# A change to a kernel

A Trainium2 kernel in raw Bass. Each change is traced through the code before it is run; then its result is given, and at the end why.

## The inputs

From the reference program:

~~~python
kernel_name = 'mk_gps_d1_gnn_r8_3be802'
~~~

The reference program's inputs, by name, type and shape:

~~~text
x: float32 [1250, 1024]
src: int32 [41250]
dst: int32 [41250]
L0_gnn_rms_w: float32 [1024]
L0_gnn_W_down: float32 [1024, 256]
L0_gnn_Wl: float32 [256, 256]
L0_gnn_Wr: float32 [256, 256]
L0_gnn_att: float32 [4, 64]
L0_gnn_W_up: float32 [256, 1024]
L0_mix_W_q: float32 [1024, 1024]
L0_mix_W_k: float32 [1024, 1024]
L0_mix_W_v: float32 [1024, 1024]
L0_ffn_gate_w: float32 [2, 1024]
L0_ffn_w1: float32 [2, 1024, 512]
L0_ffn_b1: float32 [2, 512]
L0_ffn_w2: float32 [2, 512, 1024]
L0_ffn_b2: float32 [2, 1024]
L0_ffn_sw1: float32 [1024, 512]
L0_ffn_sb1: float32 [512]
L0_ffn_sw2: float32 [512, 1024]
L0_ffn_sb2: float32 [1024]
~~~

## The kernel

This version passes the check below. Parts that the changes do not touch are left out, as marked.

~~~python
import numpy as np
import concourse.bass as bass
from concourse import mybir
from contextlib import ExitStack
f32, i32, bf16 = mybir.dt.float32, mybir.dt.int32, mybir.dt.bfloat16
ALU = mybir.AluOpType
ACT = mybir.ActivationFunctionType
AXX = mybir.AxisListType.X
N, D, HID, H, E = 1250, 1024, 256, 4, 41250
DH = HID // H
PR, T = 125, 10
NB, BR = 5, 250
KD = D // 128
# ... lines 14 to 16 left out
QC = -(-(BLOCKS + N) // 128)
SLOTS = QC + T - 1
# ... lines 19 to 23 left out
XLW, XRW = HID + H, HID + 2 * H
SUMW = HID + 2 * H + 1
RING = 4
MIX_STEPS = QC - 1
# ... lines 28 to 31 left out
RH_CUTS = (0, 9, 19, 29, QC - 2)
HOTS, EARLY = 14, 6
# ... lines 34 to 39 stand in the diff
assert E == BLOCKS * G == PR * EP == ROWS * ROW and EP % G == 0 and QC == NB * KD + 2
class Steps:
    def __init__(self, eng, sem):
        self.eng, self.sem, self.done, self.turn = eng, sem, 0, 0
# ... lines 44 to 46 left out
    def wait(self):
        self.eng.wait_ge(self.sem, self.turn + self.done)
    def link(self, ins):
        self.add(ins)
        self.wait()
def gps_layer(nc, x, src, dst, rms_w, W_down, Wl, Wr, att, W_up, W_q, W_k, W_v,
# ... lines 53 to 63 left out
    with ExitStack() as ctx:
        sb = lambda name, shape, dt=f32: ctx.enter_context(nc.sbuf_tensor(name, shape, dt))
        sem = lambda name: ctx.enter_context(nc.semaphore(name))
        WT = sb("WT", [128, 3 * KD * D])
        arena = sb("arena", [128, RING * G * XLW + G * HID])
        blk = sb("blk", [128, 6500])
        wraw = sb("wraw", [128, 2, D])
        wt = WT[:, :].rearrange("p (w k e) -> p w k e", w=3, k=KD)
        w1e = WT[:, 8192:16384].rearrange("p (e k h) -> p e k h", e=2, k=KD)
        w2e = WT[:, 16384:24576].rearrange("p (e k d) -> p e k d", e=2, k=4)
# ... lines 74 to 84 left out
        rms8 = third(5160, 128)[0:KD]
        stepS, wrapS = third(5584, 128), third(5712, 128)
        ids, fneg = third(5840, QC + 1), third(5884, 2 * QC).rearrange("p (a q) -> p a q", a=2)
        shiftA, shiftB, before = (third(7632 + PR * i, PR)[0:PR] for i in range(3))
# ... lines 89 to 100 left out
        stepR = first_w(5820, 640)[0:PR].bitcast(bf16).rearrange("p (t r) -> p t r", t=T)
# ... lines 102 to 111 left out
        RH = arena[:, 0:QC * SUMW].rearrange("p (q w) -> p q w", q=QC)
        acc = blk[0:PR, 0:T * SUMW].rearrange("p (t w) -> p t w", t=T)
        XL2 = blk[0:PR, T * SUMW:T * (SUMW + XLW)].rearrange("p (t w) -> p t w", t=T)
        diff = sb("diff", [128, 128])
        ident = sb("ident", [128, 128])
        ones = sb("ones", [128, 128])
        onesb = sb("onesb", [PR, 128], bf16)
# ... lines 119 to 122 left out
        ix = sb("ix", [PR, 16, 11])
# ... lines 124 to 131 left out
        lin = sb("lin", [PR, 5, 2, H])
        es = sb("es", [PR, 2, T, H])
        esel = sb("esel", [PR, T, H])
        TAB = sb("TAB", [128, QC, 2 * G], i32)
        XR = sb("XR", [128, RING, XRW])
        pen = sb("pen", [128, RING, G])
        sc = sb("sc", [128, RING, G, H])
        mx = sb("mx", [128, H])
        oo = sb("oo", [128, 2, HID])
# ... lines 141 to 146 stand in the diff
        left, carry = misc[0:1, 805:805 + 2 * HQ + 1], misc[0:HQ, 975:979]
        stepL, stepR_, joined = (misc[0:1, 1000 + 168 * i:1000 + 168 * i + 2 * HQ + i // 2] for i in range(3))
        FW, SM = (misc[0:HQ, a:a + 256].rearrange("p (k r) -> p k r", k=2) for a in (1505, 1761))
        cbc = misc[0:PR, :].rearrange("p (e d) -> p e d", e=2)
# ... lines 151 to 154 left out
        rq = sb("rq", [PR, T])
# ... lines 156 to 166 left out
        flat = lambda t: t.rearrange("p a b -> p (a b)")
        gT = arena[:, 4 * D:4 * D + 2 * N].rearrange("p (k r) -> p k r", k=2)
        rows = lambda a, n: arena[0:PR, a:a + n * D].rearrange("p (t d) -> p t d", t=n)
        qrow, xin, x2r = rows(0, 2), rows(2 * D, 2), rows(10692, 2)
# ... lines 171 to 177 stand in the diff
        hrow = [qrow[:, i, 0:512] for i in range(2)]
        shT = [blk[:, 2000 + 500 * i:2500 + 500 * i].rearrange("p (c r) -> p c r", c=4) for i in range(2)]
        src_sb = flat(oo[0:PR, :, :])[:, 0:EP].bitcast(i32)
        dst_sb = misc[0:PR, 1000:1000 + EP].bitcast(i32)
        slot_c = misc[0:1, ROWS:ROWS + SLOTS * (T - 1)].rearrange("p (s t) -> p s t", t=T - 1)
        hitA, hitB = (flat(XR[0:PR, :, :])[:, 420 * i:420 * i + 420].bitcast(bf16).rearrange("p (t q) -> p t q", t=T)
# ... lines 184 to 189 left out
        b2r = [flat(TAB[0:3, :, :])[:, 0:512].bitcast(f32), flat(oo[0:3, :, :])]
        gbc = blk[0:PR, 5250:5250 + D]
        ps = [ctx.enter_context(nc.psum_tensor(f"ps{i}", [128, 512], f32)) for i in range(8)]
# ... lines 193 to 202 stand in the diff
        lr_act = sem("lr_act"); wlin_ready = sem("wlin_ready"); lin_dve = sem("lin_dve"); tabs_ready = sem("tabs_ready")
# ... lines 204 to 208 left out
        scores = sem("scores"); exps = sem("exps"); mul_act = sem("mul_act"); part_sums = sem("part_sums"); sums = sem("sums"); o_ready = sem("o_ready")
# ... lines 210 to 212 left out
        q_stored = [sem("q_stored0"), sem("q_stored1")]; ssq_sum = sem("ssq_sum"); nq_act = sem("nq_act")
        ngm_ready = sem("ngm_ready"); ids_dve = sem("ids_dve"); ids_pe = sem("ids_pe"); seg_dve = sem("seg_dve"); seg_pe = sem("seg_pe")
        shift_ready = sem("shift_ready"); factor_act = sem("factor_act")
# ... lines 216 to 223 stand in the diff
        x2_dve = sem("x2_dve"); x2_stored = [sem(f"x2_stored{i}") for i in range(2)]
# ... lines 225 to 236 left out
        def mix_groups(u):
# ... lines 238 to 243 stand in the diff
            return nc.s_assert_within(tile * (QC - 1) + s, 0, T * QC - 1, skip_runtime_bounds_check_because=
                                      "tile t takes the slots from (its first chunk) + t up to (the next tile's) + t")
# ... lines 246 to 249 left out
        def _(sp):
            for s in o_stored:
                sp.sem_inc(s)
# ... lines 253 to 255 left out
            sp.dma_start(rms8, rms_w.rearrange("(k p) -> k p", p=128)).then_inc(ld_small, 16)
# ... lines 257 to 315 left out
            def store_sums(q):
                sp.wait_ge(o_ready, 2 + q + 1)
# ... lines 318 to 329 left out
            for u in range(QC - 2):
# ... lines 331 to 334 left out
                if u == KD:
                    for e, bias in enumerate((b1[0], b1[1], sb1)):
                        sp.dma_start(b1s[:, 4 * e:4 * e + 4], bias.rearrange("(k p) -> p k", p=128), allow_slow_non_contiguous=True).then_inc(ff_small, 16)
# ... lines 338 to 345 left out
                            load_xb(T + t + 2)
# ... lines 347 to 353 stand in the diff
                load_sums(i)
# ... lines 355 to 358 left out
            for h in range(2):
                for e, bias in enumerate((b2[0], b2[1], sb2)):
                    sp.dma_start(b2r[h][e:e + 1, :], bias[512 * h:512 * h + 512].rearrange("(a d) -> a d", a=1)).then_inc(b2_here, 16)
# ... lines 362 to 365 left out
            sp.dma_start(wraw[:, :, :], W_up.rearrange("(k p) d -> p k d", p=128)).then_inc(ff_w, 16)
            for e in range(2):
                sp.dma_start(w1e[:, e], w1[e].rearrange("(k p) h -> p k h", p=128)).then_inc(ff_w, 16)
            def load_row_tile(t):
                rows = slice(PR * t, PR * t + PR)
# ... lines 371 to 382 stand in the diff
            sp.dma_start(inv[:, :], inv_d.rearrange("(p i) a -> p (i a)", p=PR)).then_inc(inv_here, 16)
        @block.gpsimd
        def _(pool):
# ... lines 386 to 393 left out
            pool.wait_ge(index_ready, 1)
# ... lines 395 to 399 left out
            for q in range(QC):
# ... lines 401 to 411 left out
                g.indirect_dma_start(XR[:, r, :], None, xr_tab[:, :],
                                     bass.IndirectOffsetOnAxis(nidx[:, q:q + 1], 0)).then_inc(xl_here[r], 16)
# ... lines 414 to 419 stand in the diff
            def store_z(t):
                pool.wait_ge(z_dve, t + 1)
                g.dma_start(z_d[PR * t:PR * t + PR, :], x1r[t % 5]).then_inc(z_stored[t % 5], 16)
# ... lines 423 to 437 left out
            def sorted_rows(table, to, i, done):
                g.indirect_dma_start(to, None, table[:, :], bass.IndirectOffsetOnAxis(inv[:, i:i + 1], 0),
                                     bounds_check=N - 1, oob_is_err=False).then_inc(done, 16)
# ... lines 441 to 474 left out
        def _(act):
            for s in (o_ready, o_ready):
                act.sem_inc(s)
# ... lines 478 to 484 left out
            def deviation(b):
                act.wait_ge(var_ready, b + 1)
                a.activation(vr[:, b, 1], vr[:, b, 0], ACT.Sqrt).then_inc(std_ready, 1)
            def normalise(b):
                act.wait_ge(norm_ready, b + 1)
                for k in range(2):
                    if b:
                        act.wait_ge(xT_pe, 4 * b - 2 + 2 * k)
                    a.activation(wraw[0:PR, k, :], x_all[:, 2 * b + k, :], ACT.Identity, scale=vr[:, b, 2, k, 0:1],
                                 bias=nmr[:, b, k:k + 1]).then_inc(xn_ready, 1)
# ... lines 495 to 499 left out
            def copy_hidden(b):
                act.wait_ge(lr_pe, 2 * b)
                act.wait_ge(hT_pe, b + 1)
                a.copy(hTb, ps[4][:, 0:2 * BR].rearrange("p (k r) -> p k r", k=2)).then_inc(hT_act, 1)
# ... lines 504 to 509 left out
            act.wait_ge(dv, 1)
# ... lines 511 to 514 left out
            for b in range(NB):
                more = b < NB - 1
# ... lines 517 to 531 left out
            act.wait_ge(index_ready, 1)
# ... lines 533 to 546 left out
            def take_sum(q):
                act.wait_ge(sums, q + 1)
                if q < QC - 2:
                    act.wait_ge(o_stored[q % 2], 1 + 16 * (q // 2))
                    to = oo[:, q % 2, :]
                else:
                    to = RH[:, q, 0:HID]
                a.copy(to, ps[5 + q % 2][:, 0:HID]).then_inc(o_ready, 1)
            def key(n):
                t, h, bank = n // 4, n % 4, ps[n % 3][0:PR, :]
# ... lines 557 to 560 left out
                a.activation(bank, bank, ACT.Square, accum_out=ssk[:, t, h:h + 1]).then_inc(kq_act, 1)
            def query(n):
                t, h, bank = (n - 4 * T) // 2, n % 2, ps[n % 3][0:PR, :]
# ... lines 564 to 567 left out
                a.activation(bank, bank, ACT.Square, accum_out=ssq[:, t, h:h + 1]).then_inc(kq_act, 1)
# ... lines 569 to 575 left out
            for u in range(QC):
# ... lines 577 to 587 left out
                if u < KD:
# ... lines 589 to 611 stand in the diff
            def copy_T(t):
                act.wait_ge(xT2_pe, t + 1)
                a.copy(x2T[:, 0:4, PR * (t % 2):PR * (t % 2) + PR],
                       ps[2][:, 0:4 * PR].rearrange("p (k r) -> p k r", k=4)).then_inc(xT2_act, 1)
# ... lines 616 to 626 stand in the diff
                for c in range(3):
                    hidden(b, c)
                if more:
# ... lines 630 to 636 left out
            def sorted_T(i):
# ... lines 638 to 640 left out
                a.copy(sx2T[i % 2][:, 0:4, :], ps[2][:, 0:4 * PR].rearrange("p (k r) -> p k r", k=4)).then_inc(sT_act, 1)
            def sorted_hidden(i):
# ... lines 643 to 645 left out
                a.copy(hrow[i % 2], ps[4 + i % 2][0:PR, :]).then_inc(sh_act, 1)
# ... lines 647 to 666 left out
        def _(dve):
            for s in (slot_dve, slot_dve, slot_dve):
                dve.sem_inc(s)
# ... lines 670 to 685 left out
            for k in range(RK):
                at.link(TS(passed_row[:, k, :], nrow[0:RP, :], rows_f[:, k, ROW - 1:ROW], None, ALU.is_gt))
                STT(in_row[:, k, :], nrow[0:RP, :], rows_f[:, k, 0:1], passed_row[:, k, :], ALU.is_gt, ALU.subtract).then_inc(rows_marked, 1)
# ... lines 689 to 692 left out
            def row_stats(b):
# ... lines 694 to 697 left out
                at.wait()
                for k in range(2):
                    at.add(v.bn_aggr(mv[:, b, k, :], row(st[:, b, k])))
                at.wait()
# ... lines 702 to 705 left out
            def row_factors(b):
# ... lines 707 to 709 left out
                STT(nmr[:, b, :], mv[:, b, :, 0], -1.0, vr[:, b, 2, :, 0], ALU.mult, ALU.mult).then_inc(norm_ready, 1)
            heads_view = lambda ap: ap.rearrange("p t (h d) -> p t h d", h=H)
            all_t = lambda ap: ap[:, None, :].to_broadcast([PR, 2, HID])
            def linear(b):
# ... lines 714 to 719 left out
                dve.wait_ge(dv, at.turn + at.done)
                dve.sem_inc(lin_dve)
            def tables(b):
# ... lines 723 to 725 left out
                dve.sem_inc(tabs_ready)
                at.link(TT(tx, xr[:, :, 0:HID], xl[:, :, 0:HID], ALU.add))
                at.add(TT(lin[:, 3], xl[:, :, HID:], xr[:, :, HID:HID + H], ALU.add))
                at.link(STT(tx, tx, 0.0, all_t(att8[0:PR]), ALU.max, ALU.mult))
# ... lines 730 to 744 stand in the diff
                last = TS(wd[:, k, :], wd[:, k, :], rmsw[:, k:k + 1], None, ALU.mult)
            last.then_inc(wd_ready, 1)
            TS(att2[:, :], att8[:, :], NEG_SLOPE, None, ALU.mult)
            at.link(TS(att8[:, :], att8[:, :], 1.0 - NEG_SLOPE, None, ALU.mult))
            for i, w in enumerate((wl, wr)):
                at.link(TT(tmpX, w, att2[:, None, :].to_broadcast([128, 2, HID]), ALU.mult))
# ... lines 751 to 760 stand in the diff
                at.link(TS(to, ix[:, w, 0:T], RNE, -RNE, ALU.add, ALU.add))
# ... lines 762 to 774 stand in the diff
            at.link(TT(ix[:, 10, 0:T], ix[:, 10, 0:T], ix[:, 11, 0:T], ALU.subtract))
            at.link(TT(ix[:, 10, 0:T], ix[:, 10, 0:T], ps[3][0:PR, 32:32 + T], ALU.add))
            at.link(TT(ix[:, 8, 0:T], ix[:, 8, 0:T], ix[:, 10, 0:T], ALU.add))
            floor_div(ix[:, 12, 0:T], ix[:, 8, 0:T], 128, 0.498, 3)
            at.link(STT(ix[:, 13, 0:T], ix[:, 12, 0:T], -128.0, ix[:, 8, 0:T], ALU.mult, ALU.add))
            v.tensor_tensor(stepR, cols[0:PR, None, :].to_broadcast([PR, T, 128]),
                            ix[:, 13, 0:T, None].to_broadcast([PR, T, 128]), ALU.is_ge)
            TT(hitA[:, :, 0:QC], cols[0:PR, None, 0:QC].to_broadcast([PR, T, QC]),
               ix[:, 12, 0:T, None].to_broadcast([PR, T, QC]), ALU.is_equal)
# ... lines 784 to 796 stand in the diff
            at.link(TT(ngf[:, :], uns[:, 1], ps[3][:, 64:64 + QC], ALU.mult))
            at.link(TS(ngf[:, :], ngf[:, :], -1.0, None, ALU.add))
            TS(nidx[:, :], ngf[:, :], 0.0, None, ALU.max).then_inc(index_ready, 1)
# ... lines 800 to 813 left out
            at.wait()
# ... lines 815 to 830 left out
            STT(ngm.rearrange("p (t q) -> p t q", t=T), cols[:, 0:T, None].to_broadcast([128, T, QC]), -float(PR),
                ngf[:, None, :].to_broadcast([128, T, QC]), ALU.mult, ALU.add).then_inc(ngm_ready, 1)
            def score(q, e, uses):
# ... lines 834 to 847 left out
                TT(s, s, MR[:, None, :, q].to_broadcast([128, G, H]), ALU.subtract).then_inc(scores, 1)
# ... lines 849 to 858 left out
            def key_value(n):
                t, h, bank = n // 4, n % 4 - 2, ps[n % 3][0:PR, :]
                to = Kt[:, t % 4, 512 * h:512 * h + 512]
                dve.wait_ge(mix_pe, n + 1)
                dve.wait_ge(kq_act, 2 * t + h + 1)
                TT(to, bank, to, ALU.mult).then_inc(kv_dve, 1)
            def key_scales(b):
                dve.wait_ge(nk_act, b + 1)
                two = nk[:, 2 * b:2 * b + 2]
# ... lines 868 to 870 left out
                v.tensor_copy(rkb, two[:, :, None].to_broadcast([PR, 2, 128])).then_inc(rk_ready, 1)
            def segment_maxima():
# ... lines 873 to 897 left out
                TT(FG, MR[:, :, :], seg, ALU.subtract).then_inc(shift_ready, 1)
# ... lines 899 to 907 left out
            def scale_unit(i):
                a, z = UNITS[i], UNITS[i + 1]
                if a == 0:
# ... lines 911 to 913 left out
                    at.wait()
                    extra_columns(0, RH_CUTS[2])
                if a == RH_CUTS[2]:
                    dve.wait_ge(o_here[2], 16)
                    dve.wait_ge(o_here[3], 16)
                    dve.wait_ge(o_ready, 2 + QC)
                    extra_columns(RH_CUTS[2], QC)
                TT(r4[:, a:z], r4[:, a:z], FQ[:, a:z, :, None].to_broadcast([128, z - a, H, DH]), ALU.mult).then_inc(rh_ready, 1)
            def tile_of(s):
                return dve.value_load(slot_i[0:1, s:s + 1], min_val=0, max_val=T - 1)
            def hot_rows(s):
# ... lines 925 to 927 left out
                TT(hot[:, s % HOTS, :], cols[:, 0:PR], ngm[:, bass.ds(bias_of(s, tile), 1)].to_broadcast([128, PR]),
                   ALU.is_equal).then_inc(hot_dve, 1)
# ... lines 930 to 954 left out
            TT(rq[:, :], ssq[:, :, 0], ssq[:, :, 1], ALU.add).then_inc(ssq_sum, 1)
            scaled = 0
            t0 = tile_of(0)
            for s in range(SLOTS):
# ... lines 959 to 962 left out
                    dve.wait_ge(acc_zero, 1)
# ... lines 964 to 978 stand in the diff
            at.link(TS(es[:, 1, :, 0:1], has, -1.0, 1.0, ALU.mult, ALU.add))
            at.link(TT(es[:, 0], esel[:, :, :], wide(es[:, 1, :, 0:1]), ALU.mult))
            at.link(TT(es[:, 1], es[:, 0], acc[:, :, HID + H:HID + 2 * H], ALU.add))
            TT(es[:, 0], esel[:, :, :], es[:, 1], ALU.subtract).then_inc(self_ready, 1)
# ... lines 983 to 985 left out
            a4 = acc[:, :, 0:HID].rearrange("p t (h d) -> p t h d", h=H)
            at.link(TT(es[:, 1], es[:, 0], acc[:, :, HID:HID + H], ALU.add))
            at.link(TS(es[:, 1], es[:, 1], 1e-16, None, ALU.add))
            at.link(v.reciprocal(es[:, 1], es[:, 1]))
            for b in range(NB):
                two = slice(2 * b, 2 * b + 2)
# ... lines 992 to 1002 stand in the diff
                at.link(STT(q, q, rq[:, t:t + 1], gbc, ALU.mult, ALU.mult))
                dve.wait_ge(x_here[t % 2], 16 * (t // 2 + 1))
                if t >= 5:
                    dve.wait_ge(z_stored[t % 5], 16 * (t // 5))
                TT(x1r[t % 5], xin[:, t % 2, :], q, ALU.add).then_inc(q_dve, 1)
            def residual(t):
                x1, r = x1r[t % 5], lnv[:, t % 2]
# ... lines 1010 to 1016 stand in the diff
                at.wait()
                at.link(v.bn_aggr(r[:, 0:2], lns[:, t % 2].rearrange("p a s -> p (a s)")))
                TS(r[:, 2:3], r[:, 1:2], 1e-5, None, ALU.add).then_inc(var_dve, 1)
            def normalise(t):
                r = lnv[:, t % 2]
                dve.wait_ge(dev_act, t + 1)
                at.link(v.reciprocal(r[:, 4:5], r[:, 3:4]))
                if t >= 2:
# ... lines 1025 to 1032 stand in the diff
                v.tensor_copy(x2T[:, 4:8, PR * (t % 2):PR * (t % 2) + PR],
                              ps[3][:, 0:4 * PR].rearrange("p (k r) -> p k r", k=4)).then_inc(xT2_dve, 1)
            def add_shared(t):
                x1 = x1r[t % 5]
# ... lines 1037 to 1054 stand in the diff
            at.add(TS(lower, diff[0:PR, 0:PR], 1.0, None, ALU.is_ge))
            def flags():
                f, incl, zero = srt[:, 0, 0:T], srt[:, 1, 0:T], srt[:, 2, 0:T]
                at.wait()
# ... lines 1059 to 1082 left out
            for b in range(NB):
                if b < NB - 1:
                    mixed(2 * b + 2)
# ... lines 1086 to 1093 stand in the diff
                    add_shared(2 * b)
                    copy_T(2 * b + 2)
# ... lines 1096 to 1105 left out
            def sorted_constant(i):
                e = dve.value_load(expert[0:1, i:i + 1], min_val=0, max_val=1)
                dve.wait_ge(cb_act, 4)
                dve.wait_ge(sz_here[i % 4], 16 * (i // 4 + 1))
                at.add(TT(x1r[i % 4], x1r[i % 4], cbc[:, bass.ds(e, 1), :].rearrange("p a d -> p (a d)"), ALU.add))
            def sorted_out(i):
                z = x1r[i % 4]
                at.wait()
# ... lines 1114 to 1124 left out
        def _(pe):
            for s in (slot_pe, slot_pe, slot_pe):
                pe.sem_inc(s)
            mm = nc.tensor.matmul
            def chain(out_ap, pairs, start=True, stop=True):
                for n, (l, r) in enumerate(pairs):
                    last = mm(out_ap, l, r, start=start and n == 0, stop=stop and n == len(pairs) - 1)
                return last
            pe.wait_ge(dv, 1)
# ... lines 1134 to 1156 left out
            def left_right(b):
# ... lines 1158 to 1160 left out
                for k in range(2):
                    hb = [hTb[:, c, k * PR:k * PR + PR] for c in range(2)]
                    chain(ps[5 + k][0:PR, 0:HID], [(hb[c], wl[:, c, :]) for c in range(2)])
                    chain(ps[5 + k][0:PR, HID:], [(hb[c], wr[:, c, :]) for c in range(2)])
                    if b == 0 and k == 0:
# ... lines 1166 to 1195 stand in the diff
            mm(ps[3][:, 160:160 + QC], stepS, ids[:, 1:], start=False, stop=True).then_inc(ids_pe, 1)
# ... lines 1197 to 1203 left out
            nc.tensor.transpose(ps[4][0:HQ, 0:128], fneg.rearrange("p a q -> p (a q)"), ident[:, :]).then_inc(ids_pe, 1)
# ... lines 1205 to 1211 left out
            def sum_messages(q, e):
                if q >= 2:
                    pe.wait_ge(o_ready, 2 + q - 1)
                pe.wait_ge(part_sums, q + 1)
                chain(ps[5 + e % 2][:, 0:HID], [(ident[:, :], XL[:, (q + 2) % RING, j, 0:HID]) for j in range(G // 2)]).then_inc(sums, 1)
# ... lines 1217 to 1220 left out
            def mix_half(n, ks):
# ... lines 1222 to 1228 left out
                half = slice(512 * (n % 2), 512 * (n % 2) + 512)
# ... lines 1230 to 1285 left out
                    transpose_w(2 * KD + u, 3)
# ... lines 1287 to 1292 stand in the diff
                pe.wait_ge(rh_ready, next(i for i in range(len(UNITS)) if min(s, QC - 1) < UNITS[i]))
                pe.wait_ge(slot_dve, 3 + s - 2)
                pe.wait_ge(hot_act if on_act(s) else hot_dve, hots_of(s, on_act(s)))
# ... lines 1296 to 1318 stand in the diff
                    last = nc.tensor.transpose(ps[2 + k // 4][:, PR * (k % 4):PR * (k % 4) + PR],
                                               rows_in[:, 128 * k:128 * k + 128], ident[0:PR, 0:PR])
# ... lines 1321 to 1326 left out
            def hidden(b, c):
# ... lines 1328 to 1332 left out
                chain(ps[4 + c % 2][:, 0:BR], [(sw1s[:, k, 128 * c:128 * c + 128], x2T[:, k, :]) for k in range(KD)]).then_inc(h_pe, 1)
            def shared(t):
# ... lines 1335 to 1372 stand in the diff
                    mm(ps[0][0:PR, 0:T], lower, srt[:, 1, 0:T], start=True, stop=True)
                    mm(ps[0][0:PR, T:2 * T], ones[0:PR, 0:PR], srt[:, 1, 0:T], start=True, stop=True).then_inc(ranks_pe, 1)
                shared(2 * b)
                if more:
# ... lines 1377 to 1446 left out
~~~

## The check

Each version is built for the chip and then run in the instruction-level simulator with its race detector on. The run must end, and the outputs must be finite and agree with the reference within bounds. A version can fail by a data race, a semaphore race, a deadlock, NaN or inf, wrong values, a read of memory that it has not written, or a refusal by the build. The simulator fills memory that was never written with NaN and refuses most reads of bytes that still belong to an earlier tile.

## Change 1, to the kernel above

~~~diff
--- before.py
+++ after.py
@@ -34,6 +34,9 @@
 UNITS = (0, 3, 6, 9, 12, 15, 19, 22, 25, 29, 32, 36, QC - 2, QC)
 HQ = H * QC // 2
 BIG = 1.0e30
+CONST_ROWS = ((0, 0, 3), (0, 1, 5), (1, 1, 7), (1, 0, 6))
+CONST_FIRST, CONST_STEP, CONST_TERMS = 6, 2, 5
+CONST_COPY = {29: 0, 38: 1, 47: 2}
 RNE = 12582912.0
 NEG_SLOPE = 0.2
 assert NB % 2 == 1 and KD // 2 == NB - 1
@@ -141,6 +144,7 @@
         MR = sb("MR", [128, H, QC])
         DN = sb("DN", [128, QC, H])
         b1s = sb("b1s", [128, 12])
+        rb = sb("rb", [128, 8])
         misc = sb("misc", [128, 2 * D])
         ngm = misc[:, 0:T * QC]
         stay, fromL, fromR = misc[0:HQ, 420:549], misc[0:HQ, 549:677], misc[0:HQ, 677:805]
@@ -171,7 +175,6 @@
         x1r = [arena[0:PR, 6596 + D * i:6596 + D * i + D] for i in range(4)] + [flat(XR[0:PR, :, :])[:, 0:D]]
         x2T = blk[:, 0:2000].rearrange("p (k r) -> p k r", k=KD)
         hT = blk[:, 2000:3000].rearrange("p (c r) -> p c r", c=4)
-        rb1 = flat(XR[:, :, :])[:, 0:8 * PR].rearrange("p (c r) -> p c r", c=8)
         gwd = blk[0:PR, 3000:3000 + D]
         gw0 = blk[0:PR, 4024:4024 + D]
         sx2T = [blk[:, 1000 * i:1000 * i + 1000].rearrange("p (k r) -> p k r", k=KD) for i in range(2)]
@@ -193,10 +196,8 @@
         consts = sem("consts"); dv = sem("dv")
         ld_small = sem("ld_small"); ld_edges = sem("ld_edges"); ld_rows = sem("ld_rows"); ld_x = [sem("ld_x0"), sem("ld_x1")]; ld_wd = sem("ld_wd")
         tab_ready = sem("tab_ready"); tab_stored = sem("tab_stored")
-        rms_pe = sem("rms_pe"); rows_marked = sem("rows_marked"); rows_found = sem("rows_found"); less_ready = sem("less_ready")
-        edges_counted = sem("edges_counted"); first_edges = sem("first_edges"); next_edges = sem("next_edges")
-        unaligned = sem("unaligned"); unaligned_sums = sem("unaligned_sums"); hits = sem("hits")
-        group_counts = sem("group_counts"); index_ready = sem("index_ready")
+        search_pe = sem("search_pe"); rows_marked = sem("rows_marked"); search_dve = sem("search_dve");
+        index_ready = sem("index_ready")
         wd_ready = sem("wd_ready"); var_ready = sem("var_ready"); std_ready = sem("std_ready")
         xn_ready = sem("xn_ready"); xT_pe = sem("xT_pe"); xT_act = sem("xT_act"); norm_ready = sem("norm_ready")
         xT_stored = sem("xT_stored"); hT_pe = sem("hT_pe"); hT_act = sem("hT_act"); lr_pe = sem("lr_pe")
@@ -216,8 +217,8 @@
         o_here = [sem(f"o_here{i}") for i in range(4)]; xl2_here = sem("xl2_here")
         hot_dve = sem("hot_dve"); hot_act = sem("hot_act"); apart = sem("apart"); rh_ready = sem("rh_ready"); slot_pe = sem("slot_pe"); acc_zero = sem("acc_zero"); slot_dve = sem("slot_dve")
         self_ready = sem("self_ready"); self_act = sem("self_act"); gnn_ready = sem("gnn_ready")
-        gT_pe = sem("gT_pe"); gT_dve = sem("gT_dve")
-        ff_w = sem("ff_w"); ff_small = sem("ff_small"); gate_here = sem("gate_here"); b2_here = sem("b2_here")
+        gT_pe = sem("gT_pe"); gT_act = sem("gT_act"); self_added = sem("self_added"); q_pool = sem("q_pool"); rq_ready = sem("rq_ready")
+        ff_w = sem("ff_w"); w2_here = sem("w2_here"); ff_small = sem("ff_small"); gate_here = sem("gate_here"); b2_here = sem("b2_here")
         rb_ready = sem("rb_ready"); cb_pe = sem("cb_pe"); cb_act = sem("cb_act"); gwd_ready = sem("gwd_ready")
         x_here = [sem(f"x_here{i}") for i in range(2)]; q_here = [sem(f"q_here{i}") for i in range(2)]
         q_dve = sem("q_dve"); up_pe = sem("up_pe"); up_dve = sem("up_dve"); var_dve = sem("var_dve"); dev_act = sem("dev_act")
@@ -238,6 +239,7 @@
             return range(GROUPS * u // MIX_STEPS, GROUPS * (u + 1) // MIX_STEPS) if u < MIX_STEPS else ()
         step_of = lambda n: next(u for u in range(QC) if n in mix_groups(u))
         NORM_STEPS = [step_of(8 * b + 7) + 1 for b in range(NB)]
+        up_bank = lambda t: 6 if t == 1 else 0
         on_act = lambda s: s % 3 == 2
         hots_of = lambda s, act: sum(on_act(i) == act for i in range(s + 1))
         def bias_of(s, tile):
@@ -347,7 +349,7 @@
                 if 2 * MIX_STEPS // 3 + 1 <= u < 2 * MIX_STEPS // 3 + 5:
                     sp.wait_ge(mix_pe, 4 * T)
                     to, w = shared_loads[u - 2 * MIX_STEPS // 3 - 1]
-                    sp.dma_start(to, w).then_inc(ff_w, 16)
+                    sp.dma_start(to, w).then_inc(ff_w if u < 2 * MIX_STEPS // 3 + 3 else w2_here, 16)
             for i in range(2):
                 sp.wait_ge(o_stored[i], 1 + 16 * (QC // 2 - 1))
             for i in range(3):
@@ -371,12 +373,15 @@
                 sp.dma_start(qrow[:, t % 2, :], q_d[rows, :]).then_inc(q_here[t % 2], 16)
                 sp.dma_start(xin[:, t % 2, :], x[rows, :]).then_inc(x_here[t % 2], 16)
             sp.wait_ge(slot_dve, 3 + 27)
-            for t in range(2):
+            for t in range(4):
+                if t >= 2:
+                    sp.wait_ge(q_dve, t - 1)
                 load_row_tile(t)
-            sp.wait_ge(gnn_ready, NB)
+            sp.wait_ge(gnn_ready, 1)
+            sp.wait_ge(self_added, NB - 1)
             sp.dma_start(gwd, gate_w[1].partition_broadcast(PR)).then_inc(gate_here, 16)
             sp.dma_start(gw0, gate_w[0].partition_broadcast(PR)).then_inc(gate_here, 16)
-            for t in range(2, T):
+            for t in range(4, T):
                 sp.wait_ge(q_dve, t - 1)
                 load_row_tile(t)
             sp.wait_ge(inv_stored, 16 * T)
@@ -414,6 +419,17 @@
             pool.wait_ge(g_pe, T)
             pool.wait_ge(mix_pe, GROUPS)
             g.memset(acc, 0.0).then_inc(acc_zero, 1)
+            pool.wait_ge(rq_ready, 1)
+            for t in range(2):
+                q = qrow[:, t, :]
+                pool.wait_ge(q_here[t], 16)
+                g.tensor_tensor(q, q, gbc, ALU.mult).then_inc(q_pool, 1)
+                pool.wait_ge(q_pool, 2 * t + 1)
+                g.tensor_scalar(q, q, rq[:, t:t + 1], None, ALU.mult).then_inc(q_pool, 1)
+                pool.wait_ge(q_pool, 2 * t + 2)
+                pool.wait_ge(x_here[t], 16)
+                pool.wait_ge(slot_dve, 3 + 39 + 4 * t)
+                g.tensor_tensor(x1r[t], xin[:, t, :], q, ALU.add).then_inc(q_dve, 1)
             def store_x2(t):
                 pool.wait_ge(x2_dve, t + 1)
                 g.dma_start(x2_d[PR * t:PR * t + PR, :], x2r[:, t % 2, :]).then_inc(x2_stored[t % 2], 16)
@@ -589,23 +605,40 @@
                     transposed_w(2 * KD + u, 3)
                 if u + 2 < QC:
                     weigh(u + 2, u + 2)
+            act.wait_ge(ff_small, 16 * 3)
+            a.activation(rb[:, :], b1s[:, 0:8], ACT.Relu).then_inc(rb_ready, 1)
+            def constant_rows(c):
+                e, h, bank = CONST_ROWS[c]
+                act.wait_ge(cb_pe, c + 1)
+                a.copy(cbc[:, 1 - e, 512 * h:512 * h + 512], ps[bank][0:PR, :]).then_inc(cb_act, 1)
             act.wait_ge(ngm_ready, 1)
             for s in range(2, SLOTS, 3):
+                if s == 17:
+                    act.wait_ge(ssq_sum, 1)
+                    a.activation(rq[:, :], rq[:, :], ACT.Sqrt).then_inc(nq_act, 1)
+                if s in CONST_COPY:
+                    constant_rows(CONST_COPY[s])
                 t0 = act.value_load(slot_i[0:1, s:s + 1], min_val=0, max_val=T - 1)
                 if s >= HOTS:
                     act.wait_ge(slot_pe, 3 + s - HOTS + 1)
                 a.activation(hot[:, s % HOTS, :], cols[:, 0:PR], ACT.Abs, scale=-1.0, bias=ngm[:, bass.ds(bias_of(s, t0), 1)]).then_inc(apart, 1)
                 act.wait_ge(apart, s // 3 + 1)
                 a.activation(hot[:, s % HOTS, :], hot[:, s % HOTS, :], ACT.Relu, scale=-1.0, bias=ones[:, 0:1]).then_inc(hot_act, 1)
-            act.wait_ge(ssq_sum, 1)
-            a.activation(rq[:, :], rq[:, :], ACT.Sqrt).then_inc(nq_act, 1)
+            act.wait_ge(hot_dve, hots_of(SLOTS - 1, False))
+            constant_rows(3)
             act.wait_ge(self_ready, 1)
             a.activation(es[:, 0], es[:, 0], ACT.Exp).then_inc(self_act, 1)
-            act.wait_ge(ff_small, 16 * 3)
-            def constant_rows(e):
-                for h in range(2):
-                    act.wait_ge(cb_pe, 2 * e + h + 1)
-                    a.copy(cbc[:, 1 - e, 512 * h:512 * h + 512], ps[6 + h][0:PR, :]).then_inc(cb_act, 1)
+            a.activation(lin[:, 0, 0, 0:1], ones[0:PR, 0:1], ACT.Sqrt)
+            def scale_heads(b):
+                act.wait_ge(self_added, b)
+                for t in (2 * b, 2 * b + 1):
+                    for h in range(H):
+                        m = acc[:, t, h * DH:h * DH + DH]
+                        last = a.mul(m, m, es[:, 1, t, h:h + 1])
+                last.then_inc(gnn_ready, 1)
+            def copy_g(b):
+                act.wait_ge(gT_pe, b + 1)
+                a.copy(gT[:, :, b * BR:b * BR + BR], ps[4 + b % 2][:, 0:2 * BR].rearrange("p (k r) -> p k r", k=2)).then_inc(gT_act, 1)
             def deviation(t):
                 act.wait_ge(var_dve, t + 1)
                 a.activation(lnv[:, t % 2, 3:4], lnv[:, t % 2, 2:3], ACT.Sqrt).then_inc(dev_act, 1)
@@ -616,11 +649,17 @@
             def hidden(b, c):
                 act.wait_ge(h_pe, 4 * b + c + 1)
                 a.activation(hT[:, c, :], ps[4 + c % 2][:, 0:BR], ACT.Relu, bias=b1s[:, 8 + c:9 + c]).then_inc(h_act, 1)
+            copy_g(0)
+            scale_heads(1)
+            scale_heads(2)
+            copy_g(1)
+            scale_heads(3)
             deviation(0)
+            scale_heads(4)
             deviation(1)
-            constant_rows(0)
+            for b in range(2, NB):
+                copy_g(b)
             copy_T(0)
-            constant_rows(1)
             copy_T(1)
             for b in range(NB):
                 more = b < NB - 1
@@ -730,15 +769,15 @@
                 at.link(RED(lin[:, 2], heads_view(tx), AXX, ALU.add))
                 at.add(TT(esel[:, 2 * b:2 * b + 2, :], lin[:, 2], lin[:, 3], ALU.add))
                 TT(xr[:, :, HID + H:], lin[:, 2], lin[:, 3], ALU.add).then_inc(tabs_ready, 1)
-            dve.wait_ge(rms_pe, 1)
+            dve.wait_ge(search_pe, 1)
             at.add(v.tensor_copy(rmsw[:, :], ps[3][:, 0:KD]))
             row_stats(0)
             row_factors(0)
-            dve.wait_ge(rows_found, 1)
+            dve.wait_ge(search_pe, 2)
             for i in range(RK):
                 c = slice(512 * i, min(512 * i + 512, N))
                 last = TT(less[:, c], ps[5 + i][0:PR, 0:c.stop - c.start], nrow[0:PR, c], ALU.is_lt)
-            last.then_inc(less_ready, 1)
+            last.then_inc(search_dve, 1)
             at.wait()
             dve.wait_ge(ld_wd, 64)
             for k in range(KD):
@@ -751,10 +790,10 @@
                 last = RED(wlin[:, :, H * i:H * i + H], heads_view(tmpX), AXX, ALU.add)
                 at.link(last)
             dve.sem_inc(wlin_ready)
-            dve.wait_ge(edges_counted, 1)
+            dve.wait_ge(search_pe, 3)
             v.memset(ix[:, 2, T:], float(E))
-            v.tensor_copy(ix[:, 2, 0:T], ps[3][0:PR, 0:T]).then_inc(first_edges, 1)
-            dve.wait_ge(first_edges, 1)
+            v.tensor_copy(ix[:, 2, 0:T], ps[3][0:PR, 0:T]).then_inc(search_dve, 1)
+            dve.wait_ge(search_dve, 2)
             first = ix[:, 2, 0:T]
             def floor_div(to, a, d, margin, w):
                 at.link(TS(ix[:, w, 0:T], a, 1.0 / d, -margin, ALU.mult, ALU.add))
@@ -762,13 +801,13 @@
             floor_div(ix[:, 4, 0:T], first, G, 0.45, 3)
             at.link(STT(ix[:, 5, 0:T], ix[:, 4, 0:T], -float(G), first, ALU.mult, ALU.add))
             at.link(TS(ix[:, 5, 0:T], ix[:, 5, 0:T], 0.5, None, ALU.is_gt))
-            dve.wait_ge(next_edges, 1)
+            dve.wait_ge(search_pe, 4)
             at.link(TT(ix[:, 6, 0:T], ps[3][0:PR, 16:16 + T], first, ALU.is_gt))
-            TT(ix[:, 7, 0:T], ix[:, 5, 0:T], ix[:, 6, 0:T], ALU.mult).then_inc(unaligned, 1)
+            TT(ix[:, 7, 0:T], ix[:, 5, 0:T], ix[:, 6, 0:T], ALU.mult).then_inc(search_dve, 1)
             row_stats(1)
             row_factors(1)
             at.link(TT(ix[:, 8, 0:T], ix[:, 4, 0:T], ix[:, 5, 0:T], ALU.add))
-            dve.wait_ge(unaligned_sums, 1)
+            dve.wait_ge(search_pe, 5)
             at.add(v.memset(ix[:, 9, 0:T], 0.0))
             at.link(v.tensor_copy(ix[:, 11, 0:T], ps[3][0:PR, 48:48 + T]))
             at.link(v.tensor_tensor_scan(ix[:, 10, 0:T], ix[:, 11, 0:T], ix[:, 9, 0:T], 0.0, ALU.add, ALU.add))
@@ -784,13 +823,13 @@
             at.link(TT(hitB[:, :, 0:QC], cols[0:PR, None, 0:QC].to_broadcast([PR, T, QC]),
                        ix[:, 12, 0:T, None].to_broadcast([PR, T, QC]), ALU.is_gt))
             TT(hitA[:, :, QC:], hitA[:, :, 0:QC], ix[:, 7, 0:T, None].to_broadcast([PR, T, QC]), ALU.mult)
-            TT(hitB[:, :, QC:], hitB[:, :, 0:QC], ix[:, 7, 0:T, None].to_broadcast([PR, T, QC]), ALU.mult).then_inc(hits, 1)
+            TT(hitB[:, :, QC:], hitB[:, :, 0:QC], ix[:, 7, 0:T, None].to_broadcast([PR, T, QC]), ALU.mult).then_inc(search_dve, 1)
             at.link(TT(thr[:, :], ix[0:1, 12, 1:T], cols[0:1, 1:T], ALU.add))
             at.link(TT(slot_c, cols[0:1, 0:SLOTS, None].to_broadcast([1, SLOTS, T - 1]),
                        thr[:, None, :].to_broadcast([1, SLOTS, T - 1]), ALU.is_ge))
             at.link(RED(slot_t[:, :], slot_c, AXX, ALU.add))
             v.tensor_copy(slot_i[:, :], slot_t[:, :])
-            dve.wait_ge(group_counts, 1)
+            dve.wait_ge(search_pe, 6)
             at.link(TT(uns[:, 0], gid[:, :], ps[3][:, 64 + QC:64 + 2 * QC], ALU.subtract))
             at.link(TS(uns[:, 1], uns[:, 0], BLOCKS - 0.5, None, ALU.is_lt))
             TS(bidx[:, 0:QC], uns[:, 0], float(BLOCKS - 1), None, ALU.min)
@@ -964,15 +1003,16 @@
                 for ahead_s in ((EARLY + 2 * s, EARLY + 2 * s + 1) if s < 4 else (s + HOTS - 4,)):
                     if ahead_s < SLOTS and not on_act(ahead_s):
                         hot_rows(ahead_s)
+                if s == 24:
+                    dve.wait_ge(nq_act, 1)
+                    at.link(TS(rq[:, :], rq[:, :], 1e-12, None, ALU.max))
+                    v.reciprocal(rq[:, :], rq[:, :]).then_inc(rq_ready, 1)
                 ahead = tile_of(s + 1) if s + 1 < SLOTS else None
                 at_t = acc[:, bass.ds(t0, 1), :].rearrange("p a w -> p (a w)")
                 dve.wait_ge(slot_dve, 3 + s)
                 dve.wait_ge(slot_pe, 3 + s + 1)
                 TT(at_t, at_t, ps[s % 3][0:PR, 0:SUMW], ALU.add).then_inc(slot_dve, 1)
                 t0 = ahead
-            dve.wait_ge(nq_act, 1)
-            at.link(TS(rq[:, :], rq[:, :], 1e-12, None, ALU.max))
-            at.link(v.reciprocal(rq[:, :], rq[:, :]))
             dve.wait_ge(slot_dve, 3 + SLOTS)
             has = acc[:, :, SUMW - 1:SUMW]
             wide = lambda ap: ap.to_broadcast([PR, T, H])
@@ -992,11 +1032,11 @@
                 per_head = lambda ap: ap[:, two, :, None].to_broadcast([PR, 2, H, DH])
                 at.link(TT(x4[:, two], x4[:, two], per_head(es[:, 0]), ALU.mult))
                 at.link(TT(a4[:, two], a4[:, two], x4[:, two], ALU.add))
-                TT(a4[:, two], a4[:, two], per_head(es[:, 1]), ALU.mult).then_inc(gnn_ready, 1)
-            TS(rb1, b1s[:, 0:8, None].to_broadcast([128, 8, PR]), 0.0, None, ALU.max).then_inc(rb_ready, 1)
-            def copy_g(b):
-                dve.wait_ge(gT_pe, b + 1)
-                v.tensor_copy(gT[:, :, b * BR:b * BR + BR], ps[4 + b % 2][:, 0:2 * BR].rearrange("p (k r) -> p k r", k=2)).then_inc(gT_dve, 1)
+                if b:
+                    dve.wait_ge(dv, at.turn + at.done)
+                    dve.sem_inc(self_added)
+                else:
+                    TT(a4[:, two], a4[:, two], per_head(es[:, 1]), ALU.mult).then_inc(gnn_ready, 1)
             def mixed(t):
                 q = qrow[:, t % 2, :]
                 dve.wait_ge(q_here[t % 2], 16 * (t // 2 + 1))
@@ -1010,7 +1050,7 @@
                 dve.wait_ge(up_pe, t + 1)
                 dve.wait_ge(q_dve, t + 1)
                 for h in range(2):
-                    last = TT(x1[:, 512 * h:512 * h + 512], x1[:, 512 * h:512 * h + 512], ps[h][0:PR, :], ALU.add).then_inc(up_dve, 1)
+                    last = TT(x1[:, 512 * h:512 * h + 512], x1[:, 512 * h:512 * h + 512], ps[up_bank(t) + h][0:PR, :], ALU.add).then_inc(up_dve, 1)
                 for h in range(2):
                     dve.wait_ge(up_dve, 2 * t + h + 1)
                     at.add(v.bn_stats(lns[:, t % 2, h, :], x1[:, 512 * h:512 * h + 512]))
@@ -1025,8 +1065,10 @@
                     dve.wait_ge(x2_stored[t % 2], 16 * (t // 2))
                     dve.wait_ge(xT2_pe, t - 1)
                 TS(x2r[:, t % 2, :], x1r[t % 5], r[:, 0:1], r[:, 4:5], ALU.subtract, ALU.mult).then_inc(x2_dve, 1)
+            def gate(t):
                 dve.wait_ge(x2_dve, t + 1)
                 dve.wait_ge(gwd_ready, 1)
+                at.wait()
                 at.add(STT(gw0, x2r[:, t % 2, :], 1.0, gwd, ALU.mult, ALU.mult, accum_out=gd[:, t:t + 1]))
             def copy_T(t):
                 dve.wait_ge(xT2_pe, t + 1)
@@ -1037,18 +1079,9 @@
                 dve.wait_ge(y_pe, t + 1)
                 TT(x1[:, 0:512], x1[:, 0:512], ps[6][0:PR, :], ALU.add)
                 TT(x1[:, 512:], x1[:, 512:], ps[7][0:PR, :], ALU.add).then_inc(z_dve, 1)
-            copy_g(0)
-            mixed(0)
-            mixed(1)
-            copy_g(1)
             residual(0)
+            normalise(0)
             residual(1)
-            copy_g(2)
-            copy_g(3)
-            dve.wait_ge(gate_here, 32)
-            TT(gwd, gwd, gw0, ALU.subtract).then_inc(gwd_ready, 1)
-            normalise(0)
-            copy_g(4)
             normalise(1)
             copy_T(0)
             copy_T(1)
@@ -1086,8 +1119,14 @@
                     mixed(2 * b + 3)
                     residual(2 * b + 2)
                     residual(2 * b + 3)
-                    normalise(2 * b + 2)
-                    normalise(2 * b + 3)
+                    if b == 0:
+                        dve.wait_ge(gate_here, 32)
+                        TT(gwd, gwd, gw0, ALU.subtract).then_inc(gwd_ready, 1)
+                        gate(0)
+                        gate(1)
+                    for t in (2 * b + 2, 2 * b + 3):
+                        normalise(t)
+                        gate(t)
                     if b == NB - 2:
                         flags()
                         places()
@@ -1166,30 +1205,30 @@
                         pe.wait_ge(wlin_ready, 1)
                     chain(ps[7][0:PR, 8 * k:8 * k + 8], [(hb[c], wlin[:, c, :]) for c in range(2)]).then_inc(lr_pe, 1)
             pe.wait_ge(ld_small, 16)
-            nc.tensor.transpose(ps[3][:, 0:KD], rms8, ident[0:KD, 0:KD]).then_inc(rms_pe, 1)
+            nc.tensor.transpose(ps[3][:, 0:KD], rms8, ident[0:KD, 0:KD]).then_inc(search_pe, 1)
             pe.wait_ge(rows_marked, RK)
             for i in range(RK):
                 c = slice(512 * i, min(512 * i + 512, N))
                 last = chain(ps[5 + i][0:PR, 0:c.stop - c.start], [(rows_f[:, k, :], in_row[:, k, c]) for k in range(RK)])
-            last.then_inc(rows_found, 1)
+            last.then_inc(search_pe, 1)
             transpose_rows(0)
-            pe.wait_ge(less_ready, 1)
+            pe.wait_ge(search_dve, 1)
             for t in range(T):
                 nodes = slice(PR * t, PR * t + PR)
                 last = chain(ps[3][0:PR, t:t + 1], [(less[:, nodes], onesb[:, 0:1])] + [(passed_row[:, k, nodes], row_len[:, 0:1]) for k in range(RK)])
-            last.then_inc(edges_counted, 1)
+            last.then_inc(search_pe, 1)
             pe.wait_ge(wd_ready, 1)
             hidden(0)
-            pe.wait_ge(first_edges, 1)
-            chain(ps[3][0:PR, 16:16 + T], [(shiftA, ix[:, 2, 0:T]), (shiftB, ix[:, 2, 1:T + 1])]).then_inc(next_edges, 1)
-            pe.wait_ge(unaligned, 1)
+            pe.wait_ge(search_dve, 2)
+            chain(ps[3][0:PR, 16:16 + T], [(shiftA, ix[:, 2, 0:T]), (shiftB, ix[:, 2, 1:T + 1])]).then_inc(search_pe, 1)
+            pe.wait_ge(search_dve, 3)
             mm(ps[3][0:PR, 32:32 + T], before, ix[:, 7, 0:T], start=True, stop=True)
-            mm(ps[3][0:PR, 48:48 + T], ones[0:PR, 0:PR], ix[:, 7, 0:T], start=True, stop=True).then_inc(unaligned_sums, 1)
+            mm(ps[3][0:PR, 48:48 + T], ones[0:PR, 0:PR], ix[:, 7, 0:T], start=True, stop=True).then_inc(search_pe, 1)
             transpose_rows(1)
             left_right(0)
-            pe.wait_ge(hits, 1)
+            pe.wait_ge(search_dve, 4)
             chain(ps[3][:, 64:64 + 2 * QC], [p for t in range(T) for p in
-                  ((stepR[:, t, :], hitA[:, t, :]), (onesb[:, :], hitB[:, t, :]))]).then_inc(group_counts, 1)
+                  ((stepR[:, t, :], hitA[:, t, :]), (onesb[:, :], hitB[:, t, :]))]).then_inc(search_pe, 1)
             hidden(1)
             pe.wait_ge(ids_dve, 1)
             mm(ps[3][:, 160:160 + QC + 1], wrapS, ids, start=True, stop=False)
@@ -1287,6 +1326,19 @@
             pe.wait_ge(kq_act, 4 * T)
             def tile_of(s):
                 return pe.value_load(slot_i[0:1, s:s + 1], min_val=0, max_val=T - 1)
+            def constant_term(i):
+                c, k = divmod(i, CONST_TERMS)
+                e, h, bank = CONST_ROWS[c]
+                half = slice(512 * h, 512 * h + 512)
+                if i == 0:
+                    pe.wait_ge(rb_ready, 1)
+                    pe.wait_ge(w2_here, 32)
+                    pe.wait_ge(o_ready, 2 + QC)
+                if k < CONST_TERMS - 1:
+                    mm(ps[bank][0:PR, :], rb[:, 4 * e + k:4 * e + k + 1].to_broadcast([128, PR]), w2e[:, e, k, half], start=k == 0, stop=False)
+                else:
+                    pe.wait_ge(b2_here, 96)
+                    mm(ps[bank][0:PR, :], ones[0:3, 0:PR], b2r[h], start=False, stop=True).then_inc(cb_pe, 1)
             t0 = tile_of(0)
             for s in range(SLOTS):
                 ahead = tile_of(s + 1) if s + 1 < SLOTS else None
@@ -1296,23 +1348,26 @@
                 mm(ps[s % 3][0:PR, 0:SUMW], hot[:, s % HOTS, :], RH[:, bass.ds(chunk_of(s, t0), 1), :].rearrange("p a w -> p (a w)"),
                    start=True, stop=True).then_inc(slot_pe, 1)
                 t0 = ahead
+                i = (s - CONST_FIRST) // CONST_STEP
+                if (s - CONST_FIRST) % CONST_STEP == 0 and 0 <= i < len(CONST_ROWS) * CONST_TERMS:
+                    constant_term(i)
             def transpose_gnn(b):
                 pe.wait_ge(gnn_ready, b + 1)
                 if b >= 2:
-                    pe.wait_ge(gT_dve, b - 1)
+                    pe.wait_ge(gT_act, b - 1)
                 for h in range(2):
                     for k in range(2):
                         last = nc.tensor.transpose(ps[4 + b % 2][:, h * BR + k * PR:h * BR + k * PR + PR],
                                                    acc[:, 2 * b + k, h * 128:h * 128 + 128], ident[0:PR, 0:PR])
                 last.then_inc(gT_pe, 1)
-            transpose_gnn(0)
-            transpose_gnn(1)
-            pe.wait_ge(ff_w, 16 * 7)
+            pe.wait_ge(cb_act, len(CONST_ROWS))
+            pe.wait_ge(ff_w, 16 * 5)
             def up(t):
-                pe.wait_ge(gT_dve, t // 2 + 1)
-                pe.wait_ge(up_dve, 2 * t)
+                pe.wait_ge(gT_act, t // 2 + 1)
+                if t >= 2:
+                    pe.wait_ge(up_dve, 2 * t if t > 2 else 2)
                 for h in range(2):
-                    last = chain(ps[h][0:PR, :], [(gT[:, k, PR * t:PR * t + PR], wraw[:, k, 512 * h:512 * h + 512]) for k in range(2)])
+                    last = chain(ps[up_bank(t) + h][0:PR, :], [(gT[:, k, PR * t:PR * t + PR], wraw[:, k, 512 * h:512 * h + 512]) for k in range(2)])
                 last.then_inc(up_pe, 1)
             def transpose_rows(rows_in):
                 for k in range(KD):
@@ -1335,38 +1390,31 @@
                 b = t // 2
                 pe.wait_ge(h_act, 4 * b + 4)
                 pe.wait_ge(z_dve, t)
+                if t == 0:
+                    pe.wait_ge(up_dve, 4)
                 for h in range(2):
                     last = chain(ps[6 + h][0:PR, :], [(hT[:, c, PR * (t % 2):PR * (t % 2) + PR], sw2s[:, c, 512 * h:512 * h + 512])
                                                       for c in range(4)])
                 last.then_inc(y_pe, 1)
-            def constant_rows(e):
-                pe.wait_ge(rb_ready, 1)
-                pe.wait_ge(b2_here, 96)
-                pe.wait_ge(cb_act, 2 * e)
-                for h in range(2):
-                    half = slice(512 * h, 512 * h + 512)
-                    chain(ps[6 + h][0:PR, :], [(rb1[:, 4 * e + k, :], w2e[:, e, k, half]) for k in range(4)] +
-                          [(ones[0:3, 0:PR], b2r[h])]).then_inc(cb_pe, 1)
+            transpose_gnn(0)
             up(0)
+            transpose_gnn(1)
             up(1)
-            transpose_gnn(2)
-            transpose_gnn(3)
-            constant_rows(0)
-            transpose_gnn(4)
+            up(2)
+            for b in range(2, NB):
+                transpose_gnn(b)
             transpose_x2(0)
-            constant_rows(1)
             transpose_x2(1)
-            pe.wait_ge(cb_act, 4)
-            pe.wait_ge(gT_dve, NB)
+            pe.wait_ge(gT_act, NB)
             for b in range(NB):
                 more = b < NB - 1
                 hidden(b, 0)
                 hidden(b, 1)
                 if more:
-                    up(2 * b + 2)
+                    up(2 * b + 3)
                 hidden(b, 2)
-                if more:
-                    up(2 * b + 3)
+                if 2 * b + 4 < T:
+                    up(2 * b + 4)
                 hidden(b, 3)
                 if b == NB - 2:
                     pe.wait_ge(flags_ready, 1)
~~~

### Trace

1. Hunks in order.
 - Constants CONST_ROWS, CONST_FIRST=6, CONST_STEP=2, CONST_TERMS=5, CONST_COPY.
 - New `rb` [128,8]; `rb1` in XR removed.
 - Ten search semaphores fold into `search_pe` and `search_dve`. New: `gT_act`, `self_added`, `q_pool`, `rq_ready`, `w2_here`.
 - `up_bank`: banks 6,7 for t=1, else 0,1.
 - SP: two shared loads count on `w2_here`; row tiles 2,3 load earlier; gate loads wait `gnn_ready` 1 and `self_added` 4.
 - Pool: forms x1r[0], x1r[1].
 - ACT: Relu into rb, Sqrt of rq at s=17, constant copies in the slot loop, `scale_heads`, `copy_g`.
 - DVE: renamed waits, rq reciprocal at s=24, self loop, `gate` split from `normalise`, new order.
 - PE: renamed waits, `constant_term` in the slot loop, new order of `up` and transposes.

2. Merged semaphores. PE raises `search_pe` in queue order: rms 1, rows found 2, edges 3, next edges 4, unaligned sums 5, group counts 6. The DVE waits are 1,2,3,4,5,6 at the matching places. DVE raises `search_dve`: less 1, first 2, unaligned 3, hits 4; PE waits 1,2,3,4 and DVE waits 2. Each has one incrementing engine, and the skill states that PE matmuls complete in program order and that the DVE queue is strict FIFO. The numbers match.

3. Sizes: G=10, BLOCKS=4125, QC=42, SLOTS=51, SUMW=265. RH covers arena 0..11130. qrow is 0..2048, xin 2048..4096 (through chunk 15), x1r[0] 6596..7620 (chunks 24–28), x1r[1] 7620..8644 (chunks 28–32).

4. Does Pool overwrite RH that a slot still reads? Slot s reads chunk s−t, t≤9. Pool waits `slot_dve, 3 + 39 + 4*t`. For t=0, slots 0..38 are accumulated, and slot 39 reads chunk ≥30, beyond 28. For t=1, slot 43 reads chunk ≥34, beyond 32. Both are free. Tiles 0,1 of qrow/xin load after `3 + 27`: slot 27 reads chunk ≥18, beyond 15.

5. Pool operands: all in SBUF. Consecutive Pool operations on one tile are separated by `q_pool` waits 1,2 then 3,4. A gbc writer on DVE or ACT ahead of those points is therefore upstream of `rq_ready`.

6. q_dve now has two incrementers. Pool makes 1 and 2; DVE starts at `mixed(2)`, after `residual(0)` and `residual(1)` wait 1 and 2. The increments are ordered. SP reloads buffer 0 for t=2 at `q_dve` 1, after Pool's add consumed xin[0] and q, and buffer 1 at 2. DVE's later rq reads are behind `residual(0)`, whose q_dve comes from Pool after `rq_ready`.

7. constant_term: i runs at s=6,8,...,44, 20 terms. Rows finish at s=14, 24, 34, 44, raising `cb_pe` 1..4. ACT copies at s=29, 38, 47 (all 2 mod 3) and after the loop. At s=29 ACT waits `slot_pe` only later, for slot 15, and `cb_pe` 1 came at slot 14. At s=38 it needs slot 24; at 47, slot 34. No hot row those slots need lies behind the ACT copy, so no cycle.

8. Banks 3,5,7,6 against slot banks 0–2 are disjoint. Bank 5/6 message sums were read by ACT: `pe.wait_ge(o_ready, 2 + QC)` orders that. Each chain starts with k==0 and ends with the bias, one group per bank. Whether DVE reads bank 3 or 7 for factors during scaling stands in left-out lines. DVE work placed before the loop is covered for bank 3 by the `slot_dve` wait of slot 6, and for bank 7 the matmul at slot 26 has waited `rh_ready` past unit 19, whose second `extra_columns` precedes it.

9. Operands: `rb[:, j:j+1].to_broadcast([128, PR])` as stationary is a zero element step along the partition, and dim 0 steps one row, which fits start address plus step/count pairs. Contraction is 128 by 128. The bias term contracts 3 partitions, ones[0:3] with b2r[h], both at partition 0. `b2_here` 96 equals six loads; `w2_here` 32 equals the loads at u=30,31. `ff_w` then totals 5: two shared, W_up, two w1. The order inside shared_loads is left out.

10. Does cbc overwrite ngm (misc 0:420)? c=0 goes to misc 1024:1536, c=1 to 1536:2048, c=2 to 512:1024, c=3 to 0:512. Only c=3 touches ngm, and it follows `hot_dve` 34 of 34 and ACT's last `apart` wait of 17. The FW, SM, step and left views serve segment work before scaling as far as printed; some other misc users are in left-out lines.

11. gnn_ready: DVE raises 1 for b=0; ACT raises 2..5 after `self_added` 1..4, which DVE raises after its b=0 product and a dv wait. PE's wait for 1 cannot be met by ACT first. `es[:,1]` is reciprocal-linked before. Heads are scaled in 64-column pieces, 4 per tile, same product as per_head. A [PR,1] multiplier on ACT matches the per-partition scale the engine takes. The dummy Sqrt writes lin, dead by then.

12. Gate loads land on blk 3000..5048, inside XL2 (2650..5250). `self_added` 4 says the b=4 add is complete, so XL2 is consumed. x2T and hT overlay acc, yet they are written after transpose_x2, queued behind transpose_gnn(4).

13. Start order: PE waits cb_act 4, then transpose 0, up(0) after gT_act 1, transpose 1 after gnn_ready 2, up(1), up(2) after gT_act 2 and up_dve 2. ACT: copy_g(0), heads 1,2, copy_g(1), heads 3, deviation(0), heads 4, deviation(1). deviation(0) needs residual(0), which needs up(0). transpose 4 needs heads 4 and gT_act 3; copy_g(2) follows deviation(1), needing up(1), already issued. No cycle.

14. Bank reuse: up(2) waits up_dve 2, the residual(0) read of banks 0,1; up(3) waits 6, residual(2). shared(0) waits up_dve 4 before writing 6,7. Banks 4,5 are free under `gT_act, NB`; bank 3 for transpose_x2 is under cb_act 4.

15. Loop: b=0 issues up(3), up(4); b=1 5,6; b=2 7,8; b=3 9 only. DVE b=0: residual(2) uses up(2), residual(3) uses up(3), and up(4) waits 8, given by residual(3). At b=3, ranks on bank 0 wait `flags_ready`, after residual(9). gate(0), gate(1) read x2r before normalise(2), normalise(3) rewrite it; gate junk in gw0 is separated by `at.wait()`.

16. Space: rb adds 32 bytes per partition while the full total cannot be formed; semaphores fall by four net.

17. No fault is found. The riskiest new accesses are the ACT copies into misc during the slots, closed for ngm by `act.wait_ge(hot_dve, hots_of(SLOTS - 1, False))`, and Pool's x1r write into RH, closed by `pool.wait_ge(slot_dve, 3 + 39 + 4 * t)`. A hidden misc or bank reader is the residual risk; the forecast is a pass.

Verdict before the run: it passes the check (chance of passing: 77 in 100).

### Result

The version passed the check. It also gave the right result on a Trainium2 chip.

## Why change 1 passed

A near version failed with a data race:

~~~text
RaceCondition: Single-core race (core 0)
WRITE(blk) without proper synchronization with prior op WRITE(blk) which is DVE instruction #954, but this WRITE is only synchronized with DVE instructions through #953.
[cut]
~~~

From that version to this one:

~~~diff
--- before.py
+++ after.py
@@ -1069,4 +1069,5 @@
                 dve.wait_ge(x2_dve, t + 1)
                 dve.wait_ge(gwd_ready, 1)
+                at.wait()
                 at.add(STT(gw0, x2r[:, t % 2, :], 1.0, gwd, ALU.mult, ALU.mult, accum_out=gd[:, t:t + 1]))
             def copy_T(t):
~~~

The fragile place is the split of `gate` from `normalise`. Each `gate(t)` writes a full product into the same scratch `gw0`, which lies in `blk`, and keeps only the `accum_out` column. In the kernel before the change the product sat inside `normalise`, so the next `normalise` ran `at.link(v.reciprocal(...))`, which waits for every counted DVE instruction, before the next product wrote `gw0`.

The change puts `gate(0)` and `gate(1)` back to back in the `b == 0` branch. For `gate(1)`, `dve.wait_ge(x2_dve, t + 1)` and `dve.wait_ge(gwd_ready, 1)` are met by instructions earlier than `gate(0)`. Only the added `at.wait()` orders the second write after the first.

The near version differs in that line alone. Its message reports a WRITE(blk) unordered with a WRITE(blk) by DVE #954 and ordered only through #953. The message does not name the lines: #954 is likely the product of `gate(0)` and #953 the `gwd` subtraction that raises `gwd_ready`. Later gates have a linking `normalise` between them.

The rule, from the message, is that DVE queue order does not order two writes. The Trainium skill's page on the Vector engine measures only stale same-engine reads after writes, so wrong bytes on a chip from this pair are not run.

The trace in hindsight. Step 15 decided it: "gate junk in gw0 is separated by `at.wait()`" names the line the near version lacked, though step 17 ranked the ACT copies and Pool's write as riskier. The writer of `gbc` in step 5, the other bank and `misc` users in steps 8 and 10, and the order of `shared_loads` in step 9 rested on left-out lines. The simulator pass shows no race there, and the right result was also obtained on a chip.

To carry over. When an instruction is split out of a routine and then called twice in a row, check which wait in the old routine separated its writes to shared scratch, including output that nobody reads, and that an equivalent wait moved with it.
